# A change to a kernel

A Trainium2 kernel in Tile for eight cores. Each change is traced through the code before it is run; then its result is given, and at the end why.

## The inputs

From the reference program:

~~~python
kernel_name = 'mk_metaformer_d1_conv_nhwc256_r2_0e5ce5'
~~~

The reference program's inputs, by name, type and shape, before any split over the cores:

~~~text
x: bfloat16 [1, 192, 192, 128]
L0_conv_l_pair: bfloat16 [1, 192, 192, 128]
L0_conv_protein_pair: bfloat16 [1, 192, 192, 128]
L0_conv_inter_pair: bfloat16 [1, 192, 192, 128]
L0_conv_z_mask: bfloat16 [1, 192, 192]
L0_conv_ln_g: bfloat16 [128]
L0_conv_ln_b: bfloat16 [128]
L0_conv_lnc_g: bfloat16 [64]
L0_conv_lnc_b: bfloat16 [64]
L0_conv_Wg1: bfloat16 [128, 64]
L0_conv_bg1: bfloat16 [64]
L0_conv_Wg2: bfloat16 [128, 64]
L0_conv_bg2: bfloat16 [64]
L0_conv_Wg3: bfloat16 [128, 64]
L0_conv_bg3: bfloat16 [64]
L0_conv_W1: bfloat16 [128, 64]
L0_conv_b1: bfloat16 [64]
L0_conv_W2: bfloat16 [128, 64]
L0_conv_b2: bfloat16 [64]
L0_conv_W3: bfloat16 [128, 64]
L0_conv_b3: bfloat16 [64]
L0_conv_Wend: bfloat16 [128, 128]
L0_conv_bend: bfloat16 [128]
L0_conv_Wsum: bfloat16 [64, 128]
L0_conv_bsum: bfloat16 [128]
L0_ffn_Wr: bfloat16 [128, 8]
L0_ffn_br: bfloat16 [8]
L0_ffn_W1: bfloat16 [8, 128, 256]
L0_ffn_b1: bfloat16 [8, 256]
L0_ffn_W2: bfloat16 [8, 256, 128]
L0_ffn_b2: bfloat16 [8, 128]
L0_ffn_gamma: bfloat16 [128]
L0_ffn_beta: bfloat16 [128]
~~~

## The kernel

This version passes the check below. Parts that the changes do not touch are left out, as marked.

~~~python
import concourse.bass as bass
import concourse.tile as tile
from concourse import mybir
from concourse.libnrt import PhysicalAddress, logical_to_physical_core_id
from concourse.kernels.custom_comms.operand import get_peer_info
from concourse.masks import make_identity
A = mybir.ActivationFunctionType
ALU = mybir.AluOpType
AX = mybir.AxisListType
BF = mybir.dt.bfloat16
F32 = mybir.dt.float32
I32 = mybir.dt.int32
RG = [list(range(8))]
MAGIC = float(0x5F3759DF)
NTOK = 192 * 192
CAP = 5760.0
def input_shard_spec():
    s = ("core_a", "core_b", "hbm")
    return {
        "x": (None, s, None, None),
        "L0_conv_inter_pair": (None, s, None, None),
        "L0_conv_z_mask": (None, s, None),
        "L0_conv_l_pair": (None, None, s, None),
        "L0_conv_protein_pair": (None, None, s, None),
    }
def kernel(tc, ins, outs):
    nc = tc.nc
    V, S, P, T, SP = nc.vector, nc.scalar, nc.gpsimd, nc.tensor, nc.sync
# ... lines 29 to 34 left out
    ):
        mm_cm = tc.psum_pool(name="mm", bufs=3)
        mmp = mm_cm.__enter__()
        wk = tc.sbuf_pool(name="work", bufs=2)
        wk_cm, wk = wk, wk.__enter__()
        sm_cm = tc.psum_pool(name="small", bufs=1)
        smp = sm_cm.__enter__()
        bank = smp.tile([128, 512], F32, name="bank")
        bank_bc = bank[:, 0:384].bitcast(BF)
        bank_st = bank[:, 384:456].rearrange("p (a s) -> p a s", s=2)
        def mm(n=128, name="mm"):
            return mmp.tile([128, 2, 512], F32, name=name, tag="mm")
        ones = cst.tile([128, 128], BF, name="ones")
# ... lines 48 to 51 left out
        ident = cst.tile([128, 128], BF, name="ident")
# ... lines 53 to 57 left out
        def load_row(v, u, nm):
            t = big.tile([128, 2, 6, 128], BF, name=nm, offset=[32768, 96832, 99904][u])
            SP.dma_start(
                out=t[:], in_=v[1536 * u:1536 * u + 1536, :].rearrange("(h p a) c -> p h a c", h=2, p=128)
            )
            return t
        def load_col(v, u, nm, perm):
            t = wk.tile([96, 2, 8, 128], BF, name=nm, tag="nat", bufs=4)
            if perm:
                for hi in range(2):
                    SP.dma_start(out=t[:, hi], in_=v[:, 8 * u:8 * u + 8, :].rearrange(
                        "(a h b) k c -> h a b k c", h=2, b=4)[hi])
                return t
            SP.dma_start(out=t[:], in_=v[:, 8 * u:8 * u + 8, :].rearrange("(i p) k c -> p i k c", p=96))
            return t
        ET = mybir.EngineType
        x_nat = []
        for u in range(3):
            t = wk.tile([128, 2, 6, 128], BF, name=f"x_nat{u}", tag="nat", bufs=4)
# ... lines 77 to 81 left out
        wraw = big.tile([128, 512], BF, name="wraw", offset=53760)
        w_order = ["Wg1", "W1", "Wg2", "W2", "Wg3", "W3", "Wend"]
        def load_w(n, eng):
            w = ins["L0_conv_" + n]
            pos = 64 * w_order.index(n)
            eng.dma_start(out=wraw[:, pos:pos + w.shape[1]], in_=w[:, :])
        for n in w_order[4:]:
            load_w(n, S)
        bt = cst.tile([8, 128], BF, name="bt")
        gt = cst.tile([4, 128], BF, name="gt")
# ... lines 92 to 102 left out
        inv = cst.tile([128, 1], BF, name="inv")
        V.memset(inv[:], 1.0 / 128)
        ind2 = cst.tile([128, 2], BF, name="ind2")
# ... lines 106 to 108 left out
        warm = cst.tile([128, 8], F32, name="warm")
        S.activation(warm[:, 0:1], inv[:], A.Sigmoid)
        cmat = cst.tile([128, 128], BF, name="cmat")
        V.tensor_scalar(cmat[:], ident[:], 1.0 / 128, None, ALU.subtract)
        cmat64 = cst.tile([64, 64], BF, name="cmat64")
        V.tensor_scalar(cmat64[:], ident[0:64, 0:64], 1.0 / 64, None, ALU.subtract)
        def tr_tile(name, big_slot=False):
            if big_slot:
                return mm(name=name)[:, 0, :].bitcast(BF)
            return smp.tile([128, 1024], BF, name=name, tag="tr", bufs=1)[:]
        lncol = cst.tile([128, 4], F32, name="lncol")
        lnb = cst.tile([128, 2], BF, name="lnb")
        wscl = big.tile([128, 512], BF, name="wscl", offset=54784)
        wc = cst.tile([128, 512], BF, name="wc")
        colb = cst.tile([128, 8], F32, name="colb")
        wss = cst.tile([64, 128], BF, name="wss")
        wsc = cst.tile([128, 128], BF, name="wsc")
        wsraw = cst.tile([64, 128], BF, name="wsraw")
        m_hc = big.tile([128, 3, 768], BF, name="m_hc", offset=49152)
        def load_masks():
            SP.dma_start(out=wsraw[:], in_=ins["L0_conv_Wsum"][:, :])
            for h in range(2):
                SP.dma_start(
                    out=m_hc[64 * h:64 * h + 64],
                    in_=ins["L0_conv_z_mask"][:, :, :].rearrange(
                        "b (u h k) s -> h b u (k s)", u=3, h=2)[h].to_broadcast([64, 3, 768]))
        def prep_a():
            pc = mm(name="pc")[:, 0, :]
            T.matmul(pc[:, 0:4], gt[:], ident[0:4, 0:4], start=True, stop=True)
            V.tensor_copy(lncol[:, 0:2], pc[:, 0:2])
            V.tensor_copy(lncol[0:64, 2:4], pc[0:64, 2:4])
            V.tensor_copy(lnb[:, 0:1], pc[:, 1:2])
            V.tensor_copy(lnb[0:64, 1:2], pc[0:64, 3:4])
            V.tensor_scalar(wscl[:], wraw[:], lncol[:, 0:1], 0.375, ALU.mult, ALU.mult)
            V.tensor_scalar(wss[:], wsraw[:], lncol[0:64, 2:3], None, ALU.mult)
        def prep_b():
            pw = mm(name="pw")
            T.matmul(pw[:, 0, :], cmat[:], wscl[:], start=True, stop=True)
            for h in range(2):
                T.matmul(pw[64 * h:64 * h + 64, 1, 0:128], cmat64[:], wss[:], start=True, stop=True)
            V.tensor_copy(wc[:], pw[:, 0, :])
            V.tensor_copy(wsc[:], pw[:, 1, 0:128])
        def prep_c():
            pm = mm(name="pb")
            pb = pm[:, 0, :]
            T.matmul(pb[:, 0:8], bt[:], ident[0:8, 0:8], start=True, stop=False)
            for j in range(6):
                for h in range(2):
                    T.matmul(pb[64 * h:64 * h + 64, j:j + 1], wraw[:, 64 * j:64 * j + 64], lnb[:, 0:1],
                             start=False, stop=False)
            T.matmul(pb[:, 6:7], wraw[:, 384:512], lnb[:, 0:1], start=False, stop=False)
            T.matmul(pb[:, 7:8], wsraw[:], lnb[0:64, 1:2], start=False, stop=True)
            V.tensor_copy(colb[:], pb[:, 0:8])
        def newton_steps(m, e2, n, dst, eps, gain=1.0):
            m2 = wk.tile([128, 64], F32, name="nwm2", tag="nwm2", bufs=2)[:, :n]
            v = wk.tile([128, 64], F32, name="nwv", tag="nwv", bufs=3)[:, :n]
            y = wk.tile([128, 64], F32, name="nwy", tag="nwy", bufs=2)[:, :n]
            t = wk.tile([128, 64], F32, name="nwt", tag="nwt", bufs=2)[:, :n]
            w = wk.tile([128, 64], F32, name="nww", tag="nww", bufs=2)[:, :n]
            return [
                lambda: S.activation(m2, m, A.Square),
                lambda: V.scalar_tensor_tensor(v, e2, eps, m2, ALU.add, ALU.subtract),
            ] + rsqrt_steps(v, y, t, w, dst, gain)
        def rsqrt_steps(v, y, t, w, dst, gain=1.0):
            steps = [
                lambda: V.tensor_scalar(y.bitcast(I32), v.bitcast(I32), -0.5, MAGIC, ALU.mult, ALU.add),
                lambda: V.scalar_tensor_tensor(t, y, 1.0, y, ALU.mult, ALU.mult),
                lambda: V.tensor_tensor(t, t, v, ALU.mult),
                lambda: V.scalar_tensor_tensor(w, t, -10.0 / 3, t, ALU.add, ALU.mult),
            ]
            if gain == 1.0:
                return steps + [lambda: V.scalar_tensor_tensor(dst, w, 5.0, y, ALU.add, ALU.mult)]
            return steps + [lambda: V.tensor_scalar(w, w, 5.0, gain, ALU.add, ALU.mult),
                            lambda: V.tensor_tensor(dst, w, y, ALU.mult)]
        def rstd_act(m, e2, n, dst, eps):
            m2 = wk.tile([128, 64], F32, name="nwm2", tag="nwm2", bufs=2)[:, :n]
            v = wk.tile([128, 64], F32, name="nwv", tag="nwv", bufs=3)[:, :n]
            S.activation(m2, m, A.Square)
            V.scalar_tensor_tensor(v, e2, eps, m2, ALU.add, ALU.subtract)
            S.activation(m2, v, A.Sqrt)
            with nc.allow_low_precision(reason="the factor is used in bf16"):
                V.reciprocal(dst, m2)
        GX = (1.0 + 1e-5) ** -0.5
        EX = 1e-11 / (1.0 + 1e-5)
        def bcast(rs, h, name, spare=False):
            bc = tr_tile(name)[:, 0:768] if spare else bank_bc
            for a in range(6):
                T.transpose(bc[:, 128 * a:128 * a + 128], rs[:, h, a:a + 1].to_broadcast([128, 128]), ident[:])
            return bc
        queue = []
        values = []
        def main_op():
            if queue:
                queue.pop(0)()
        def gate(xs, gi, vi, dst, at=False):
            G = mm(name="G")
            for j in range(2):
                for h in range(2):
                    c0 = 768 * h + 384 * j
                    T.matmul(G[64 * h:64 * h + 64, j, 0:384], wc[:, 64 * gi:64 * gi + 64], xs[:, c0:c0 + 384],
                             start=True, stop=True)
            sg = wk.tile([128, 2, 384], BF, name="sg", tag="sg", bufs=3)
            S.activation(sg[:], G[:, :, 0:384], A.Sigmoid, bias=colb[:, gi:gi + 1])
            def value():
                W = mm(name="Vv")
                for j in range(2):
                    for h in range(2):
                        c0 = 768 * h + 384 * j
                        T.matmul(W[64 * h:64 * h + 64, j, 0:384], wc[:, 64 * vi:64 * vi + 64], xs[:, c0:c0 + 384],
                                 start=True, stop=True)
                if at:
                    V.scalar_tensor_tensor(dst.rearrange("p (t j a) -> p j a t", a=3, j=2),
                                           W[:, :, 0:384].rearrange("p j (a t) -> p j a t", a=3), colb[:, vi:vi + 1],
                                           sg[:].rearrange("p j (a t) -> p j a t", a=3), ALU.add, ALU.mult)
                else:
                    V.scalar_tensor_tensor(dst.rearrange("p (j n) -> p j n", j=2), W[:, :, 0:384], colb[:, vi:vi + 1],
                                           sg[:], ALU.add, ALU.mult)
                main_op()
            values.append(value)
        d_ab1 = big.tile([96, 2, 8, 192], BF, name="d_ab1", offset=0)
        d_ab2 = big.tile([96, 2, 8, 192], BF, name="d_ab2", offset=6144)
        d_pp = big.tile([96, 2, 8, 192], BF, name="d_pp", offset=12288)
        d_lp = big.tile([96, 2, 8, 192], BF, name="d_lp", offset=18432)
        recv = big.tile([128, 12, 192], BF, name="recv", offset=73728)
        ssum = big.tile([9, 8], F32, name="ssum", offset=96768)
        shared = [d_ab1, d_ab2, d_pp, d_lp, recv, ssum]
        with tc.collective(replica_groups=RG, shared_outs=[t[:] for t in shared], sems=7) as cc:
            sems = cc.sems
            xraw = big.tile([128, 6, 768], BF, name="xraw", offset=78336)
            xs_x = big.tile([128, 24 * 192], BF, name="xs_x", offset=58368)
            s_ab1 = wk.tile([128, 3, 768], BF, name="s_ab1", tag="s_gate", bufs=2)
            s_ab2 = big.tile([128, 3, 768], BF, name="s_ab2", offset=24576)
            abip = big.tile([128, 3, 768], BF, name="abip", offset=67584)
            gm = big.tile([128, 6, 768], BF, name="gm", offset=87552)
            s_g = {"ab1": s_ab1}
            nats, raws, rss, xss, sts, items, later = {}, {}, {}, {}, {}, [], []
            def load(t, u):
                if t == 0:
                    return x_nat[u]
                return load_col((lpv, ppv)[t - 1], u, f"nat{t}_{u}", t == 2)
            def stage_a(i):
# ... lines 250 to 252 left out
                if t in (0, 3):
                    tiles, pt = [nat[:, h, a] for a in range(6)], 128
                else:
                    tiles, pt = [nat[:, i2, 4 * h + k if t == 2 else 2 * k + h] for k in range(4) for i2 in range(2)], 96
                for a, tl in enumerate(tiles):
                    T.transpose(tr[:, a * pt:(a + 1) * pt], tl, ident[:pt, :pt])
                warm_tr(tr, 4 if i < 6 else 6 if i < LAG else 0)
                if t == 3:
                    if h == 0:
                        xss[t, u] = wk.tile([128, 1536], BF, name="xs_i", tag="nat", bufs=4)[:]
                    raw = xss[t, u][:, 768 * h:768 * h + 768]
                    if h == 1:
                        idle.append(lambda: g_ip(u))
                else:
                    raw = xraw[:, 2 * u + h] if t == 0 else wk.tile([128, 768], BF, name="rawc", tag="rawc", bufs=13)[:]
                    raws[i] = raw
                cp = V.tensor_copy if i == 1 else S.copy
                if t == 3:
                    (S.copy if h else V.tensor_copy)(raw, tr[:, 0:768])
                elif pt == 128:
                    cp(raw.rearrange("p (t a) -> p t a", a=6), tr[:, 0:768].rearrange("p (a t) -> p t a", a=6))
                else:
                    cp(raw, tr[:, 0:768])
                return tr
            def warm_tr(tr, n):
                for k in range(n):
                    T.transpose(tr[:, 768 + 128 * (k % 2):896 + 128 * (k % 2)], ident[:], ident[:])
            nops, pops, lazy = [], [], []
            def natural_ops():
                s6 = wk.tile([128, 36, 6], F32, name="ns6", tag="ns6", bufs=1)
                d, w, v, y, t, rs = [wk.tile([128, 36], F32, name=m, tag=m, bufs=1) for m in
                                     ("nsd", "nsw", "nsv", "nsy", "nst", "nsr")]
                def col(c):
                    return nats[3, c // 12][:, c // 6 % 2, c % 6]
                nops.extend([lambda c=c: V.bn_stats(s6[:, c], col(c)) for c in range(36)])
                nops.extend([
                    lambda: V.tensor_tensor(d[:], s6[:, :, 1], s6[:, :, 4], ALU.subtract),
                    lambda: V.scalar_tensor_tensor(w[:], s6[:, :, 2], 128 * 1e-5, s6[:, :, 5], ALU.add, ALU.add),
                    lambda: V.scalar_tensor_tensor(y[:], d[:], 0.25, d[:], ALU.mult, ALU.mult),
                    lambda: V.scalar_tensor_tensor(v[:], w[:], 1.0 / 128, y[:], ALU.mult, ALU.add),
                ] + rsqrt_steps(v[:], y[:], t[:], w[:], rs[:]))
                nops.extend([lambda c=c: V.tensor_scalar(col(c), col(c), rs[:, c:c + 1], None, ALU.mult)
                             for c in range(18)])
                pops.extend([lambda k=k: P.tensor_tensor(
                    nats[3, k // 2][:, k % 2], nats[3, k // 2][:, k % 2],
                    rs[:, 6 * k:6 * k + 6].unsqueeze(2).to_broadcast([128, 6, 128]), ALU.mult) for k in range(3, 6)])
            def natural(i):
                for ops, n in ((nops, slot_n.get(i, 0)), (pops, int(i in (16, 17, 18)))):
                    for f in ops[:n]:
                        f()
                    del ops[:n]
            sqs = {}
            def stage_sq(i):
                sqs[i] = wk.tile([128, 768], BF, name="sq", tag="sq", bufs=4)
                if i in (10, 12, 15, 17):
                    S.activation(sqs[i][:], raws[i], A.Square)
                elif i in (7, 9, 11, 13):
                    P.tensor_tensor(sqs[i][:], raws[i], raws[i], ALU.mult)
                else:
                    V.tensor_tensor(sqs[i][:], raws[i], raws[i], ALU.mult)
                for _ in range(4 if i < LAG else 1):
                    main_op()
            def stage_st(i):
# ... lines 316 to 322 left out
                if i % 6 == 5:
                    rss[t] = wk.tile([128, 6, 6], BF, name="rs", tag="rs", bufs=2)
                    steps = newton_steps(sts[t][:, :, 0], sts[t][:, :, 1], 36,
                                         rss[t][:].rearrange("p b a -> p (b a)"),
                                         EX if t == 0 else 1e-5, GX if t == 0 else 1.0)
                    steps[0]()
                    steps[1]()
                    queue.extend(steps[2:])
            def stage_b(i, late):
                t, u, h = i // 6, i % 6 // 2, i % 2
                while i % 6 == 0 and queue:
                    main_op()
                if h == 0:
                    xss[t, u] = (xs_x[:, 1536 * u:1536 * u + 1536] if t == 0 else
                                 wk.tile([128, 1536], BF, name="xs", tag="xs_c", bufs=2)[:])
                bc = bcast(rss[t], 2 * u + h, "bc", late and h == 1)
                V.tensor_tensor(xss[t, u][:, 768 * h:768 * h + 768], raws[i], bc, ALU.mult)
                main_op()
                if h == 1:
                    items.extend(stage_c(t, u))
            def send_units(dst, src, u, sem):
                n = 0
                for h in range(2):
                    n += cc.remote_dma_broadcast_einops(
                        dst[32 * u:32 * u + 32, h],
                        src[64 * h:64 * h + 64, u].rearrange("c (k n) -> c k n", k=4),
                        remote_sem=sem, rearrange="R (S c) k n -> S (R k) c n")
                return n
            tot = {1: 0, 2: 0, 0: 0}
            def g_ab1(u):
                ab1 = wk.tile([128, 768], BF, name="ab1", tag="ab1", bufs=2)
                gate(xss[0, u], 0, 1, ab1[:])
                def mask():
                    P.tensor_tensor(s_ab1[:, u], ab1[:], m_hc[:, u], ALU.mult)
                    tot[0] += send_units(d_ab1, s_ab1, u, sems[0])
                    if u == 2:
                        cc.wait_inc(sems[0], tot[0], acquire=[d_ab1[:]])
                later.append(mask)
            def g_ab2(u):
                ab2 = wk.tile([128, 768], BF, name="ab2", tag="ab1", bufs=2)
                gate(xss[0, u], 2, 3, ab2[:])
                def mask():
                    P.tensor_tensor(s_ab2[:, u], ab2[:], m_hc[:, u], ALU.mult)
                    if u == 2:
                        n = 0
                        for h in range(2):
                            n += cc.remote_dma_broadcast_einops(
                                d_ab2[:, h], s_ab2[64 * h:64 * h + 64].rearrange("c u (k n) -> c (u k) n", k=4),
                                remote_sem=sems[1], rearrange="R (S c) k n -> S (R k) c n")
                        cc.wait_inc(sems[1], n, acquire=[d_ab2[:]])
                later.append(mask)
            def g_col(t, u):
                if u == 0:
                    s_g[t] = wk.tile([128, 3, 768], BF, name=f"s_c{t}", tag="s_gate", bufs=2)
                dst, sem = (d_lp, sems[3]) if t == 1 else (d_pp, sems[2])
                gate(xss[t, u], 0 if t == 1 else 2, 1 if t == 1 else 3, s_g[t][:, u])
                def send():
                    if t == 2:
                        tot[t] += send_units(dst, s_g[t], u, sem)
                    elif u == 2:
                        for h in range(2):
                            tot[t] += cc.remote_dma_broadcast_einops(
                                dst[:, h], s_g[t][64 * h:64 * h + 64].rearrange("c u (k n) -> c (u k) n", k=4),
                                remote_sem=sem, rearrange="R (S c) k n -> S (R k) c n")
                    if u == 2:
                        cc.wait_inc(sem, tot[t], acquire=[dst[:]])
                later.append(send)
            def g_ab3(u):
                ab3 = wk.tile([128, 768], BF, name="ab3", tag="ab1", bufs=2)
                gate(xss[0, u], 4, 5, ab3[:])
                later.append(lambda: P.tensor_tensor(abip[:, u], ab3[:], m_hc[:, u], ALU.mult))
            def g_ip(u):
                gip = wk.tile([128, 768], BF, name="gip", tag="gip", bufs=2)
                gate(xss[3, u], 0, 1, gip[:], True)
                later.append(lambda: (V if u else P).tensor_tensor(abip[:, u], abip[:, u], gip[:], ALU.mult))
            def g_e(b):
                E = mm(name="E")
                for j in range(2):
                    c0 = 768 * b + 384 * j
                    T.matmul(E[:, j, 0:384], wc[:, 384:512], xs_x[:, c0:c0 + 384], start=True, stop=True)
                S.activation(gm[:, b].rearrange("p (j n) -> p j n", j=2), E[:, :, 0:384], A.Sigmoid,
                             bias=colb[:, 6:7])
                lazy.append(lambda: P.tensor_tensor(gm[:, b], gm[:, b], maskB[:, 768 * b:768 * b + 768], ALU.mult))
            def stage_c(t, u):
                if t == 0:
                    return [lambda: g_ab1(u), lambda: g_ab2(u)]
                if t == 3:
                    return [lambda: g_ip(u)]
                return [lambda: g_col(t, u)]
            neg = cst.tile([128, 9], BF, name="neg")
            pws = []
            def ffn_prep_a():
                V.memset(wr_raw[:, 8:9], 1.0 / 128)
                V.memset(neg[:], 0.0)
                V.memset(neg[:, 8:9], -1.0)
                P.iota(tie[:], pattern=[[1, 8]], base=0, channel_multiplier=0, allow_small_or_imprecise_dtypes=True)
                P.iota(iot[:], pattern=[[0, 1]], base=0, channel_multiplier=1, allow_small_or_imprecise_dtypes=True)
            def ffn_prep_b():
                pw1 = tr_tile("pw1").bitcast(F32)
                T.matmul(pw1[:, 0:16], b1raw[:], ident[0:16, 0:16], start=True, stop=True)
                T.matmul(pw1[0:9, 16:24], neg[:], wr_raw[:, 0:8], start=True, stop=False)
                T.matmul(pw1[0:9, 16:24], ident[0:8, 0:9], ident[0:8, 0:8], start=False, stop=True)
                T.matmul(pw1[:, 128:256], ones[0:1, :], rows2[:, 0:128], start=True, stop=True)
                T.matmul(pw1[:, 264:265], rows2[:, 128:256], ones[0:1, 0:1], start=True, stop=True)
                T.matmul(pw1[:, 256:264], ones[0:1, :], rows2[:, 256:264], start=True, stop=True)
                pws.append(pw1)
            def ffn_prep_c():
                pw1 = pws[0]
# ... lines 431 to 436 left out
                b2m = cst.tile([8, 1], F32, name="b2m")
                V.tensor_reduce(b2m[:], b2raw[:], AX.X, ALU.add)
                V.tensor_scalar(b2m[:], b2m[:], 1.0 / 128, None, ALU.mult)
                for j in range(4):
                    V.tensor_scalar(b2c[:, j], b2raw[:], b2m[:, 0:1], None, ALU.subtract)
            def w1_prep(*qs):
                for q in qs:
                    pq = tr_tile("pq", True).bitcast(F32)
                    T.matmul(pq, cmat[:], w1raw[:].rearrange("p e f -> p (e f)")[:, 512 * q:512 * q + 512],
                             start=True, stop=True)
                    (V.tensor_copy if q > 1 else S.copy)(w1c[:, 512 * q:512 * q + 512], pq)
            w1raw = w2raw = None
            def ffn_loads_a():
                SP.dma_start(out=maskB[:], in_=ins["L0_conv_z_mask"][:, :, :].rearrange("b r s -> b (r s)").to_broadcast([128, 4608]))
                SP.dma_start(out=b1raw[:], in_=ins["L0_ffn_b1"][:, :].rearrange("e (h f) -> (e h) f", h=2))
                SP.dma_start(out=b2raw[:], in_=ins["L0_ffn_b2"][:, :])
                SP.dma_start(out=wr_raw[:, 0:8], in_=ins["L0_ffn_Wr"][:, :])
                SP.dma_start(out=rows2[:, 0:128], in_=ins["L0_ffn_gamma"][:].unsqueeze(0))
                SP.dma_start(out=rows2[:, 128:256], in_=ins["L0_ffn_beta"][:].unsqueeze(0))
                SP.dma_start(out=rows2[:, 256:264], in_=ins["L0_ffn_br"][:].unsqueeze(0))
            def ffn_loads():
                nonlocal w1raw, w2raw
                w1raw = big.tile([128, 8, 256], BF, name="w1raw", offset=24576)
                SP.dma_start(out=w1raw[:], in_=ins["L0_ffn_W1"][:, :, :].rearrange("e d f -> d e f"))
                w2raw = big.tile([128, 8, 2, 128], BF, name="w2raw", offset=28672)
                SP.dma_start(out=w2raw[:], in_=ins["L0_ffn_W2"][:, :, :].rearrange("e (h f) d -> f e h d", h=2))
            b1raw = cst.tile([16, 128], BF, name="b1raw")
            b2raw = cst.tile([8, 128], BF, name="b2raw")
            wr_raw = cst.tile([128, 9], BF, name="wr_raw")
            rows2 = cst.tile([1, 264], BF, name="rows2")
            maskB = cst.tile([128, 24 * 192], BF, name="maskB")
            w1c = big.tile([128, 8 * 256], BF, name="w1c", offset=105472)
            w2c = big.tile([128, 16, 128], BF, name="w2c", offset=109568)
            tie = cst.tile([128, 8], F32, name="tie")
            iot = cst.tile([8, 1], F32, name="iot")
            b2c = cst.tile([8, 4, 128], BF, name="b2c")
            b1c = cst.tile([128, 16], F32, name="b1c")
            rmat = cst.tile([9, 8], F32, name="rmat")
            gammaB = cst.tile([128, 128], F32, name="gammaB")
            brB = cst.tile([128, 8], F32, name="brB")
            betac = cst.tile([128, 1], F32, name="betac")
            e_ab2 = big.tile([96, 2, 16, 96], BF, name="e_ab2", offset=36864)
            blk = big.tile([96, 2, 8, 192], BF, name="blk", offset=43008)
            w2mean = cst.tile([128, 16], F32, name="w2mean")
            def w2_mean(q):
                V.tensor_reduce(w2mean[:, 4 * q:4 * q + 4], w2raw[:].rearrange("p e h d -> p (e h) d")[:, 4 * q:4 * q + 4],
                                AX.X, ALU.add)
            def einsum(k):
                hi, cg = k // 2, k % 2
                B = mm(name="B")
                for cq in range(4):
                    c = 4 * cg + cq
                    o = B[0:96, cq // 2, (cq % 2) * 192:(cq % 2) * 192 + 192]
                    for hk in range(2):
                        T.matmul(o, e_ab2[:, hk, 2 * c + hi], d_lp[:, hk, c], start=hk == 0, stop=False)
                    for hk in range(2):
                        T.matmul(o, d_pp[:, hk, c, 96 * hi:96 * hi + 96], d_ab1[:, hk, c],
                                 start=False, stop=hk == 1)
                dst = blk[:, hi, 4 * cg:4 * cg + 4].rearrange("p (j c) n -> p j (c n)", j=2)
                S.copy(dst[:, 0], B[0:96, 0, 0:384])
                V.tensor_copy(dst[:, 1], B[0:96, 1, 0:384])
                if cg == 0:
                    return
# ... lines 500 to 504 left out
            def ab2_in(q):
                sh, g = q // 2, q % 2
                tr = tr_tile("tre", True)
                for k in range(8):
                    c, hi = 4 * g + k // 2, k % 2
                    T.transpose(tr[0:96, 96 * k:96 * k + 96],
                                d_ab2[:, hi, c].rearrange("p (m s) -> p s m", s=2)[:, sh], ident[0:96, 0:96])
                dst = e_ab2[:, sh, 8 * g:8 * g + 8].rearrange("p f n -> p (f n)")
                S.copy(dst, tr[0:96, 0:768])
            idle = [lambda u=u: g_ab3(u) for u in range(3)]
            es_ = [lambda b=b: g_e(b) for b in range(6)]
            extra = es_[:4] + [lambda: None] + [lambda q=q: ab2_in(q) for q in range(4)] + [lambda: None] * 7 + es_[4:]
            LAG = 11
            slot_b = {j + LAG + (j >= 6): [j] for j in range(12)}
            slot_b.update({24: [12, 13], 25: [14, 15], 26: [16, 17]})
            slot_st = {}
            for j in range(18):
                slot_st.setdefault(j + (3 if j < 9 else 2), []).append(j)
            slot_n = {3: 1, 4: 1, 5: 2, 6: 2, 7: 1, 8: 1, 9: 5, 10: 8, 11: 5, 12: 5, 13: 5, 14: 11, 15: 4, 16: 4, 17: 4, 18: 4, 19: 2}
            prep = {3: load_masks, 6: prep_a, 7: prep_b, 10: prep_c, 16: ffn_loads_a, 18: ffn_loads, 20: ffn_prep_a,
                    27: ffn_prep_b, 28: ffn_prep_c}
            order_cm = tc.manual_schedule(engines={ET.PE, ET.Activation, ET.DVE, ET.Pool, ET.SP})
            order_cm.__enter__()
            if True:
                for u in range(3):
                    nats[0, u] = x_nat[u]
                nats[1, 0] = load(1, 0)
                for n in w_order[:4]:
                    load_w(n, SP)
                i = 0
                natural_ops()
                while i < 33 or items or idle or later or queue or values or extra or lazy:
                    now, later = later, []
                    ready, items[:] = items[:], []
                    if i % 2 == 0 and 8 <= i + 6 < 18:
                        nats[(i + 6) // 6, (i + 6) % 6 // 2] = load((i + 6) // 6, (i + 6) % 6 // 2)
                    if i in (0, 2, 4):
                        u = i // 2
                        nats[3, u] = load_row(ipv, u, f"ip_nat{u}")
                    if 0 <= i - 1 < 18:
                        stage_sq(i - 1)
                    for j in slot_b.get(i, ()):
                        stage_b(j, i >= 24)
                    while values:
                        values.pop(0)()
                    for f in now:
                        f()
                    if i >= 21 and lazy:
                        lazy.pop(0)()
                    natural(i)
                    tr = None
# ... lines 556 to 559 left out
                    if ready:
                        ready.pop(0)()
                    elif idle and (0, 2) in xss and i > LAG + 6 and not 29 <= i < 33:
                        idle.pop(0)()
                    for j in slot_st.get(i, ()):
                        stage_st(j)
                    if 10 <= i < 18:
                        warm_tr(tr, {10: 22, 11: 8, 12: 8, 13: 8, 14: 8, 15: 6, 16: 4, 17: 3}[i])
                    if i >= 17 and extra:
                        extra.pop(0)()
                    if 29 <= i < 33:
                        einsum(i - 29)
                    if 28 <= i < 32:
                        w2_mean(i - 28)
                    if i >= 18:
                        main_op()
                        main_op()
                    items[:0] = ready
                    i += 1
                w1_prep(0, 1, 2, 3)
                S.activation(warm[:, 1:2], warm[:, 0:1], A.Sqrt)
                pz = mm(name="pz")
                for k in range(28):
                    T.matmul(pz[:, 0, 0:128], ones[:], ident[:], start=True, stop=True)
                V.tensor_scalar(w2mean[:], w2mean[:], 1.0 / 128, None, ALU.mult)
                P.tensor_tensor(w2c[:], w2raw[:].rearrange("p e h d -> p (e h) d"),
                                w2mean[:].unsqueeze(2).to_broadcast([128, 16, 128]), ALU.subtract)
            wk_cm.__exit__(None, None, None)
            wk_cm = tc.sbuf_pool(name="work2", bufs=2, reuse_waits="tile")
            wk = wk_cm.__enter__()
            x1, xs1, x1b = [None] * 6, [None] * 6, [None] * 6
            tb = smp.tile([128, 1024], BF, name="tb", tag="tr", bufs=1)
            lgt = tb[:].bitcast(F32)[0:9, 0:384]
            spare = tb[:].bitcast(F32)[:, 384:512]
            lsum = cst.tile([9, 1], F32, name="lsum")
            def busy_pe(n, src=None):
                for k in range(n):
                    T.matmul(spare, ones[:], (ident if src is None else src)[:, 0:128], start=True, stop=True)
            tl = {}
            def t_bs(u):
                Bs = wk.tile([128, 768], BF, name="Bs", tag="Bs", bufs=3)
                V.tensor_tensor(Bs[:], recv[:, 4 * u:4 * u + 4].rearrange("p i j -> p (i j)"), abip[:, u], ALU.add)
                tl["Bs", u] = Bs
            def t_bq(u):
                Bs = tl["Bs", u]
                Bq = wk.tile([128, 768], BF, name="Bq", tag="sq", bufs=3)
                if u != 1:
                    V.tensor_tensor(Bq[:], Bs[:], Bs[:], ALU.mult)
                else:
                    S.activation(Bq[:], Bs[:], A.Square)
                tl["Bq", u] = Bq
            def t_st(u):
                Bs, Bq = tl["Bs", u], tl["Bq", u]
                st = bank[:, 384 + 24 * u:408 + 24 * u].rearrange("p (s a h) -> p s a h", s=2, h=2)
                for a in range(6):
                    T.matmul(st[:, 0, a, :], Bs[:, 128 * a:128 * a + 128], ind2[:], start=True, stop=True)
                    T.matmul(st[:, 1, a, :], Bq[:, 128 * a:128 * a + 128], ind2[:], start=True, stop=True)
            def t_r1(u0, u1, between=()):
                n = u1 - u0
                st = bank[:, 384 + 24 * u0:384 + 24 * u1].rearrange("p (u s a) -> p u s a", u=n, s=2)
                rbm, m2, v = [wk.tile([128, n, 12], t, name=f"{m}{u0}", bufs=1)
                              for m, t in (("rbm", BF), ("rm2", F32), ("rv", F32))]
                S.activation(m2[:], st[:, :, 0], A.Square)
                V.scalar_tensor_tensor(v[:], st[:, :, 1], 1e-5, m2[:], ALU.add, ALU.subtract)
                for g, *b in between:
                    g(*b)
                S.activation(m2[:], v[:], A.Sqrt)
                with nc.allow_low_precision(reason="the factor is used in bf16"):
                    V.reciprocal(rbm[:], m2[:])
                for k in range(n):
                    tl["rbm", u0 + k] = rbm[:, k].rearrange("p (a h) -> p a h", h=2)
            def t_bn(*units):
                bcs = mm(name="bcB")
                for k, u in enumerate(units):
                    rbm, bc = tl["rbm", u], bcs[:, k, :].bitcast(BF)[:, 0:768]
                    for a in range(6):
                        for h in range(2):
                            T.transpose(bc[64 * h:64 * h + 64, 128 * a:128 * a + 128],
                                        rbm[:, a, h:h + 1].to_broadcast([128, 64]), ident[:])
                for k, u in enumerate(units):
                    tl["bc", u] = bcs[:, k, :].bitcast(BF)[:, 0:768]
            def t_bnv(u):
                Bn = wk.tile([128, 768], BF, name="Bn", tag="Bn", bufs=3)
                V.tensor_tensor(Bn[:], tl["Bs", u][:], tl["bc", u], ALU.mult)
                tl["Bn", u] = Bn
            def t_p2(u, h):
                hs = slice(64 * h, 64 * h + 64)
                P2 = mm(name="P2")
                for j in range(2):
                    T.matmul(P2[:, j, 0:384], wsc[hs], tl["Bn", u][hs, 384 * j:384 * j + 384], start=True, stop=True)
                t1 = wk.tile([128, 768], BF, name="t1", tag="t1", bufs=3)
                S.activation(t1[:].rearrange("p (j n) -> p j n", j=2), P2[:, :, 0:384], A.Identity,
                             bias=colb[:, 7:8])
                tl["t", u, h] = t1
            def t_x1(u, h):
                b = 2 * u + h
                tmp = wk.tile([128, 768], BF, name="tmp", tag="tmp", bufs=2)
                V.tensor_tensor(tmp[:], tl["t", u, h][:], gm[:, b], ALU.mult)
                x1[b] = wk.tile([128, 768], BF, name=f"x1_{b}", bufs=1)
                V.tensor_tensor(x1[b][:], tmp[:], xraw[:, b], ALU.add)
            def t_sq(u, h):
                sq1 = wk.tile([128, 768], BF, name="sq1", tag="sq", bufs=3)
                S.activation(sq1[:], x1[2 * u + h][:], A.Square)
                tl["sq", u, h] = sq1
            def t_st2(u, h):
                b = 2 * u + h
                if h == 0:
                    tl["st2", u] = bank[:, 456 + 24 * (u % 2):480 + 24 * (u % 2)].rearrange("p (a s) -> p a s", s=2)
                st2 = tl["st2", u]
                for a in range(6):
                    T.matmul(st2[:, 6 * h + a, 0:1], x1[b][:, 128 * a:128 * a + 128], inv[:], start=True, stop=True)
                    T.matmul(st2[:, 6 * h + a, 1:2], tl["sq", u, h][:, 128 * a:128 * a + 128], inv[:], start=True, stop=True)
            def t_r2(u):
                st2 = tl["st2", u]
                r1 = wk.tile([128, 2, 6], BF, name="r1", tag="rs", bufs=3)
                rstd_act(st2[:, :, 0], st2[:, :, 1], 12, r1[:].rearrange("p h a -> p (h a)"), 1e-5)
                tl["r", u] = r1
            def t_xs(u):
                bcs = mm(name="bcB")
                for h in range(2):
                    bc1 = bcs[:, h, :].bitcast(BF)[:, 0:768]
                    for a in range(6):
                        T.transpose(bc1[:, 128 * a:128 * a + 128], tl["r", u][:, h, a:a + 1].to_broadcast([128, 128]), ident[:])
                for h in range(2):
                    b = 2 * u + h
                    xs1[b] = wk.tile([128, 768], BF, name=f"xs1_{b}", bufs=1)
                    V.tensor_tensor(xs1[b][:], x1[b][:], bcs[:, h, :].bitcast(BF)[:, 0:768], ALU.mult)
            def t_lg(b):
                for j in range(12):
                    T.matmul(lgt[:, 64 * b:64 * b + 64], wr_raw[:], xs1[b][:, 64 * j:64 * j + 64],
                             start=j == 0, stop=j == 11)
            def x1_tr(b):
                Xp = mm(name="Xp")[:, 0, :].bitcast(BF)
                for q in range(6):
                    T.transpose(Xp[:, 128 * q:128 * q + 128], tl["x1e", b][:].rearrange("p (t a) -> p a t", a=6)[:, q], ident[:])
                tl["Xp", b] = Xp
            def x1_ev(b, cp):
                x1b[b] = wk.tile([128, 768], BF, name=f"x1b{b}", bufs=1)
                cp(x1b[b][:], tl["Xp", b][:, 0:768])
            def x1_out(b):
                x1_tr(b)
                x1_ev(b, S.copy)
            def x1_beta(b, eng):
                x1e = wk.tile([128, 768], BF, name="x1e", tag="x1e", bufs=5)
                eng.tensor_scalar(x1e[:], x1[b][:], betac[:, 0:1], None, ALU.add)
                tl["x1e", b] = x1e
            def t_busy(n):
                for k in range(n):
                    T.matmul(pz[:, 0, 0:128], ones[:], ident[:], start=True, stop=True)
            def exp_table():
                S.activation(warm[0:9, 2:3], warm[0:9, 0:1], A.Exp, scale=0.0)
            for f, *a in [
                (t_bs, 0), (t_bq, 0), (t_busy, 10), (t_bs, 1), (t_st, 0), (t_bs, 2), (t_r1, 0, 1, [(t_bq, 2)]), (t_bq, 1), (t_busy, 12),
                (t_bn, 0), (t_bnv, 0), (t_st, 1), (t_st, 2), (t_r1, 1, 3), (t_p2, 0, 0), (t_p2, 0, 1), (busy_pe, 6),
                (t_bn, 1, 2), (busy_pe, 14), (t_x1, 0, 0), (t_sq, 0, 0), (x1_beta, 0, P), (t_bnv, 1), (t_p2, 1, 0), (t_x1, 0, 1), (t_sq, 0, 1), (t_bnv, 2),
                (busy_pe, 8), (t_st2, 0, 0), (t_p2, 1, 1), (t_x1, 1, 0), (busy_pe, 8), (t_st2, 0, 1), (t_r2, 0), (t_sq, 1, 0), (x1_beta, 1, P),
                (t_p2, 2, 0), (busy_pe, 10), (t_x1, 1, 1), (t_sq, 1, 1), (t_xs, 0), (t_st2, 1, 0), (t_p2, 2, 1), (t_x1, 2, 0),
                (busy_pe, 12), (t_st2, 1, 1), (t_r2, 1), (x1_beta, 2, P), (t_sq, 2, 0), (t_x1, 2, 1), (t_sq, 2, 1), (t_lg, 0), (t_xs, 1), (t_st2, 2, 0),
                (t_lg, 1), (busy_pe, 4), (t_st2, 2, 1), (t_r2, 2), (exp_table,), (x1_out, 0), (t_lg, 2), (t_lg, 3), (x1_beta, 3, P), (t_xs, 2),
                (busy_pe, 8), (t_lg, 4), (t_lg, 5), (x1_out, 1), (busy_pe, 8),
            ]:
                f(*a)
            V.tensor_reduce(lsum[:], lgt, AX.X, ALU.add)
            n = cc.remote_dma_broadcast_einops(ssum[:], lsum[:], remote_sem=sems[6], repeat="R p c -> S p (R c)")
            cc.wait_inc(sems[6], n, acquire=[ssum[:]])
# ... lines 725 to 730 left out
            stot = cst.tile([9, 1], F32, name="stot")
            V.tensor_reduce(stot[:], ssum[:], AX.X, ALU.add)
            lg = bank[:, 480:488]
            T.matmul(lg, stot[:].to_broadcast([9, 128]), rmat[:], start=True, stop=True)
            busy_pe(40)
            sm = cst.tile([128, 64], F32, name="sm")
            lgs = sm[:, 0:8]
            V.tensor_tensor(lgs, lg, brB[:], ALU.add)
            mx8 = sm[:, 8:16]
            rw = sm[:, 16:24]
            mxx = cst.tile([128, 1], F32, name="mxx")
            V.tensor_reduce(mxx[:], lgs, AX.X, ALU.max, negate=True)
            ss = cst.tile([128, 2], F32, name="ss")
            x1_ev(5, S.copy)
            S.activation(rw, lgs, A.Exp, bias=mxx[:], accum_out=ss[:, 0:1])
            S.activation(warm[:, 3:4], warm[:, 0:1], A.Gelu)
# ... lines 747 to 751 left out
            idx = cst.tile([128, 8], mybir.dt.uint32, name="idx")
            V.max_index(out=idx[:], in_max=mx8, in_values=rw)
            tw = cst.tile([128, 8], F32, name="tw")
            V.tensor_scalar(tw[:, 0:1], mx8[:, 0:1], -0.5, None, ALU.mult)
            w1s = cst.tile([128, 2, 256], BF, name="w1s")
            w2s = cst.tile([128, 2, 256], BF, name="w2s")
            b1s = cst.tile([128, 2, 2], F32, name="b1s")
            fetch = [(V, V.value_load(idx[0:1, 0:1], min_val=0, max_val=7)), (P, P.value_load(idx[0:1, 1:2], min_val=0, max_val=7))]
            for k, (eng, e) in enumerate(fetch):
                eng.tensor_copy(w1s[:, k], w1c[:].rearrange("p (e f) -> p e f", e=8)[:, bass.ds(e, 1), :].rearrange("p o f -> p (o f)"))
                eng.tensor_copy(b1s[:, k], b1c[:].rearrange("p (e h) -> p e h", h=2)[:, bass.ds(e, 1), :].rearrange("p o f -> p (o f)"))
            S.activation(sm[:, 48:56], mx8, A.Tanh, bias=tw[:, 0:1], scale=0.5)
            V.tensor_scalar(sm[:, 48:56], sm[:, 48:56], -1.0, 1.0, ALU.mult, ALU.add)
            V.reciprocal(sm[:, 48:56], sm[:, 48:56])
            V.tensor_reduce(tw[:, 1:2], sm[:, 48:56], AX.X, ALU.add)
            V.tensor_tensor(tw[:, 5:6], sm[:, 49:50], sm[:, 48:49], ALU.subtract)
            V.tensor_scalar(tw[:, 1:2], tw[:, 1:2], -4.0, 2.0, ALU.add, ALU.mult)
            V.reciprocal(tw[:, 4:5], tw[:, 1:2])
            idf = cst.tile([128, 2], F32, name="idf")
            V.tensor_copy(idf[:], idx[:, 0:2])
            wd2 = cst.tile([8, 3], F32, name="wd2")
# ... lines 773 to 775 left out
            def mix():
                S.activation(tw[:, 6:7], tw[:, 5:6], A.Tanh, scale=tw[:, 4:5])
                V.tensor_scalar(tw[:, 2:3], tw[:, 6:7], -0.5, 0.5, ALU.mult, ALU.add)
                V.tensor_scalar(tw[:, 3:4], tw[:, 6:7], 0.5, 0.5, ALU.mult, ALU.add)
                V.tensor_scalar(wd2[:, 2:3], wd2[:, 0:1], tw[0:8, 2:3], None, ALU.mult)
                def w2_mix(k):
                    V.tensor_scalar(w2s[:, k], w2c[:].rearrange("p (e h) d -> p e (h d)", h=2)[:, bass.ds(es[k], 1), :].rearrange("p o f -> p (o f)"),
                                    tw[:, 2 + k:3 + k], None, ALU.mult)
                w2_mix(0)
                V.scalar_tensor_tensor(wd[:], wd2[:, 1:2], tw[0:8, 3:4], wd2[:, 2:3], ALU.mult, ALU.add)
                w2_mix(1)
            wd = cst.tile([8, 1], BF, name="wd")
# ... lines 788 to 790 left out
            pf = h_cm.__enter__().tile([128, 4096], F32, name="pf")
            ot = [big.tile([128, 6, 128], BF, name=f"ot{b}", offset=78336 + 1536 * b) for b in range(6)]
# ... lines 793 to 797 left out
            junk = wk.tile([128, 128], BF, name="junk", bufs=1)
            def width(k):
                return sum(q1 - q0 for _, q0, q1 in pieces[k])
            def hidden(k, f):
                nonlocal hn
                n = 128 * width(k)
                H = pf[:, 512 * (hn % 3):512 * (hn % 3) + n]
# ... lines 805 to 810 left out
                ht = wk.tile([128, 4, 128], BF, name=f"ht{f}", tag=f"ht{f}", bufs=3)
                S.activation(ht[:].rearrange("p a t -> p (a t)")[:, 0:n], H, A.Gelu, bias=b1f[:, f:f + 1])
                hts[k, f] = ht
            def second(k, lo, hi):
                n = width(k)
                U = pf[:, 1536 + 512 * (k % 4):2048 + 512 * (k % 4)].rearrange("p (a c) -> p a c", c=128)
# ... lines 817 to 826 left out
            def second_by_rows(k):
                n = width(k)
                U = pf[:, 1536 + 512 * (k % 4):2048 + 512 * (k % 4)].rearrange("p (a c) -> p a c", c=128)
                us[k] = U
                cols = [(b, q) for b, q0, q1 in pieces[k] for q in range(q0, q1)]
                T.matmul(U[:, 0:n], wd[:].to_broadcast([8, 128]), b2c[:, 0:n], start=True, stop=False)
                for a, (b, q) in enumerate(cols):
                    T.matmul(U[:, a], xs1[b][:].rearrange("p (t a) -> p a t", a=6)[:, q], cmat[:], start=False, stop=False)
                for f in range(4):
                    for a in range(n):
                        T.matmul(U[:, a], hts[k, f][:, a], w2f[:, 128 * f:128 * f + 128], start=False,
                                 stop=f == 3 and a == n - 1)
# ... lines 839 to 843 left out
            def squares(k):
                g, o = place[k]
                for a in range(width(k)):
                    if o + a >= shared[g]:
                        break
                    if o + a == 0:
                        sqs[g] = wk.tile([128, 4], F32, name="sq4", tag="sq4", bufs=3)
                    S.activation(junk[:], us[k][:, a], A.Square, accum_out=sqs[g][:, o + a:o + a + 1])
            def stats(k):
                g, o = place[k]
                if o == 0:
                    s6s[g] = wk.tile([128, 8, 6], F32, name="s6", tag="s6", bufs=2)
                return [lambda a=a: V.bn_stats(s6s[g][:, o + a], us[k][:, a]) for a in range(width(k))
                        if o + a >= shared[g]]
            def chain(g):
                nq, s6 = sum(width(k) for k in groups[g]), s6s[g]
                d = wk.tile([128, 16], F32, name="dd", tag="dd", bufs=2)
                v, y, t, w = [wk.tile([128, 64], F32, name=m, tag=m, bufs=2)[:, :nq] for m in ("fv", "fy", "ft", "fw")]
                rf = wk.tile([128, 8], F32, name="rf", tag="rf", bufs=3)
# ... lines 863 to 871 left out
            def final(k):
                z = wk.tile([128, 4, 128], BF, name="z", tag="z", bufs=2)
                ops = [
                    lambda a=a: V.scalar_tensor_tensor(z[:, a], us[k][:, a], fin[k][:, a:a + 1], gammaB[:], ALU.mult, ALU.mult)
                    for a in range(width(k))
                ]
                o = 0
                for b, q0, q1 in pieces[k]:
                    ops.append(lambda b=b, q0=q0, q1=q1, o=o: V.tensor_tensor(
                        ot[b][:, q0:q1], z[:, o:o + q1 - q0], x1b[b][:].rearrange("p (a c) -> p a c", c=128)[:, q0:q1], ALU.add))
                    o += q1 - q0
                return ops
            def run(*lists):
                lists = [list(x) for x in lists]
                while any(lists):
                    for x in lists:
                        if x:
                            x.pop(0)()
# ... lines 890 to 907 left out
                def idle_pe(n):
                    for j in range(n):
                        T.matmul(pf[:, 3584:3712], ones[:], ident[:], start=True, stop=True)
# ... lines 911 to 925 left out
        alls = [big.tile([128, 8, 768], BF, name=f"all{k}", offset=12288 * k) for k in range(6)]
# ... lines 927 to 933 left out
                def core(q):
                    return PhysicalAddress.from_phys(logical_to_physical_core_id(t0 + q, arm.node_id_4),
                                                     node_id=arm.node_id_4)
# ... lines 937 to 958 left out
~~~

## The check

Each version is built for the chip and then run in the instruction-level simulator with its race detector on. The run must end, and the outputs must be finite and agree with the reference within bounds. A version can fail by a data race, a semaphore race, a deadlock, NaN or inf, wrong values, a read of memory that it has not written, or a refusal by the build. The simulator fills memory that was never written with NaN and refuses most reads of bytes that still belong to an earlier tile. Tile gives a tile its slot at its first write; tiles of one tag take their slots in the order in which the code first writes them, while other ready work may be reordered; a deadlock over slots is found when the kernel is built.

## Change 1, to the kernel above

~~~diff
--- before.py
+++ after.py
@@ -200,14 +200,15 @@
         def main_op():
             if queue:
                 queue.pop(0)()
-        def gate(xs, gi, vi, dst, at=False):
+        def gate(xs, gi, vi, dst, at=False, sg=None, defer=None):
             G = mm(name="G")
             for j in range(2):
                 for h in range(2):
                     c0 = 768 * h + 384 * j
                     T.matmul(G[64 * h:64 * h + 64, j, 0:384], wc[:, 64 * gi:64 * gi + 64], xs[:, c0:c0 + 384],
                              start=True, stop=True)
-            sg = wk.tile([128, 2, 384], BF, name="sg", tag="sg", bufs=3)
+            if sg is None:
+                sg = wk.tile([128, 2, 384], BF, name="sg", tag="sg", bufs=3)
             S.activation(sg[:], G[:, :, 0:384], A.Sigmoid, bias=colb[:, gi:gi + 1])
             def value():
                 W = mm(name="Vv")
@@ -216,7 +217,11 @@
                         c0 = 768 * h + 384 * j
                         T.matmul(W[64 * h:64 * h + 64, j, 0:384], wc[:, 64 * vi:64 * vi + 64], xs[:, c0:c0 + 384],
                                  start=True, stop=True)
-                if at:
+                if defer is not None:
+                    defer.append(lambda: V.scalar_tensor_tensor(
+                        dst.rearrange("p (t j a) -> p j a t", a=3, j=2), W[:, :, 0:384].rearrange("p j (a t) -> p j a t", a=3),
+                        colb[:, vi:vi + 1], sg[:].rearrange("p j (a t) -> p j a t", a=3), ALU.add, ALU.mult))
+                elif at:
                     V.scalar_tensor_tensor(dst.rearrange("p (t j a) -> p j a t", a=3, j=2),
                                            W[:, :, 0:384].rearrange("p j (a t) -> p j a t", a=3), colb[:, vi:vi + 1],
                                            sg[:].rearrange("p j (a t) -> p j a t", a=3), ALU.add, ALU.mult)
@@ -277,7 +282,7 @@
             def warm_tr(tr, n):
                 for k in range(n):
                     T.transpose(tr[:, 768 + 128 * (k % 2):896 + 128 * (k % 2)], ident[:], ident[:])
-            nops, pops, lazy = [], [], []
+            nops, pops, lazy, defer = [], [], [], []
             def natural_ops():
                 s6 = wk.tile([128, 36, 6], F32, name="ns6", tag="ns6", bufs=1)
                 d, w, v, y, t, rs = [wk.tile([128, 36], F32, name=m, tag=m, bufs=1) for m in
@@ -392,8 +397,13 @@
                 gate(xss[0, u], 4, 5, ab3[:])
                 later.append(lambda: P.tensor_tensor(abip[:, u], ab3[:], m_hc[:, u], ALU.mult))
             def g_ip(u):
-                gip = wk.tile([128, 768], BF, name="gip", tag="gip", bufs=2)
-                gate(xss[3, u], 0, 1, gip[:], True)
+                if u < 2:
+                    gip = wk.tile([128, 768], BF, name="gip", tag="gip", bufs=2)
+                    gate(xss[3, u], 0, 1, gip[:], True)
+                else:
+                    gip = big.tile([128, 768], BF, name="gip2", offset=36864)
+                    sg2 = big.tile([128, 2, 384], BF, name="sg2", offset=38400)
+                    gate(xss[3, u], 0, 1, gip[:], True, sg2, defer)
                 later.append(lambda: (V if u else P).tensor_tensor(abip[:, u], abip[:, u], gip[:], ALU.mult))
             def g_e(b):
                 E = mm(name="E")
@@ -444,7 +454,7 @@
                     pq = tr_tile("pq", True).bitcast(F32)
                     T.matmul(pq, cmat[:], w1raw[:].rearrange("p e f -> p (e f)")[:, 512 * q:512 * q + 512],
                              start=True, stop=True)
-                    (V.tensor_copy if q > 1 else S.copy)(w1c[:, 512 * q:512 * q + 512], pq)
+                    S.copy(w1c[:, 512 * q:512 * q + 512], pq)
             w1raw = w2raw = None
             def ffn_loads_a():
                 SP.dma_start(out=maskB[:], in_=ins["L0_conv_z_mask"][:, :, :].rearrange("b r s -> b (r s)").to_broadcast([128, 4608]))
@@ -533,7 +543,7 @@
                     load_w(n, SP)
                 i = 0
                 natural_ops()
-                while i < 33 or items or idle or later or queue or values or extra or lazy:
+                while i < 35:
                     now, later = later, []
                     ready, items[:] = items[:], []
                     if i % 2 == 0 and 8 <= i + 6 < 18:
@@ -576,7 +586,10 @@
                         main_op()
                     items[:0] = ready
                     i += 1
-                w1_prep(0, 1, 2, 3)
+                assert not (items or idle or queue or extra)
+                for f in values + lazy:
+                    f()
+                w1_prep(0, 1)
                 S.activation(warm[:, 1:2], warm[:, 0:1], A.Sqrt)
                 pz = mm(name="pz")
                 for k in range(28):
@@ -596,6 +609,9 @@
                 for k in range(n):
                     T.matmul(spare, ones[:], (ident if src is None else src)[:, 0:128], start=True, stop=True)
             tl = {}
+            def t_ip():
+                for f in defer + later:
+                    f()
             def t_bs(u):
                 Bs = wk.tile([128, 768], BF, name="Bs", tag="Bs", bufs=3)
                 V.tensor_tensor(Bs[:], recv[:, 4 * u:4 * u + 4].rearrange("p i j -> p (i j)"), abip[:, u], ALU.add)
@@ -709,7 +725,7 @@
             def exp_table():
                 S.activation(warm[0:9, 2:3], warm[0:9, 0:1], A.Exp, scale=0.0)
             for f, *a in [
-                (t_bs, 0), (t_bq, 0), (t_busy, 10), (t_bs, 1), (t_st, 0), (t_bs, 2), (t_r1, 0, 1, [(t_bq, 2)]), (t_bq, 1), (t_busy, 12),
+                (t_bs, 0), (t_bq, 0), (t_ip,), (t_busy, 10), (t_bs, 1), (t_st, 0), (t_bs, 2), (t_r1, 0, 1, [(t_bq, 2)]), (t_bq, 1), (w1_prep, 2, 3), (t_busy, 12),
                 (t_bn, 0), (t_bnv, 0), (t_st, 1), (t_st, 2), (t_r1, 1, 3), (t_p2, 0, 0), (t_p2, 0, 1), (busy_pe, 6),
                 (t_bn, 1, 2), (busy_pe, 14), (t_x1, 0, 0), (t_sq, 0, 0), (x1_beta, 0, P), (t_bnv, 1), (t_p2, 1, 0), (t_x1, 0, 1), (t_sq, 0, 1), (t_bnv, 2),
                 (busy_pe, 8), (t_st2, 0, 0), (t_p2, 1, 1), (t_x1, 1, 0), (busy_pe, 8), (t_st2, 0, 1), (t_r2, 0), (t_sq, 1, 0), (x1_beta, 1, P),
~~~

### Trace

1. Hunks in order.
 - `gate` gains `sg=None, defer=None`; `sg` comes from tag "sg" only if none is passed.
 - `value()` may append its VectorE op to `defer` instead of issuing it.
 - A new list `defer`.
 - `g_ip(2)` uses `gip2` (big, 36864) and `sg2` (big, 38400) in place of tags "gip" and "sg".
 - `w1_prep` evacuates always with `S.copy`.
 - The loop becomes `while i < 35`; after it come an assert, `values + lazy`, and `w1_prep(0, 1)`.
 - New `t_ip` runs `defer + later`.
 - The tail list gains `(t_ip,)` after `(t_bq, 0)` and `(w1_prep, 2, 3)` before `(t_busy, 12)`.

2. Does the fixed trip count leave work behind? `stage_b(j)` runs at i=11..16 for j=0..5, at 18..23 for j=6..11, then in pairs at 24, 25 and 26. An item added in trip i is ready in trip i+1, since `ready` is copied at the top.
 - i=12 adds ab1(0) and ab2(0), popped at 13 and 14.
 - i=14 adds ab1(1) and ab2(1), popped at 15 and 16.
 - i=16 adds ab1(2) and ab2(2), popped at 17 and 18.
 - i=19, 21 and 23 add col(1,0..2), popped at 20, 22 and 24.
 - i=24, 25 and 26 add col(2,0..2), popped at 25, 26 and 27.

 `items` is empty after 27.

3. `idle` starts with three g_ab3. `idle.append(lambda: g_ip(u))` in `stage_a` adds g_ip(0..2). The call line of `stage_a` is left out; its index serves t=3 for 18..23, so the three appends fit 19, 21 and 23. Idle pops need an empty `ready`, i > 17 and not 29..32. That gives 19, 21 and 23 for g_ab3, 28 for g_ip(0), 33 for g_ip(1) and 34 for g_ip(2). So `idle` is empty at the assert, with g_ip(2) in the very last trip.

4. `extra` holds 4+1+4+7+2 = 18 entries, popped at i=17..34, which is 18 trips. It ends empty. `queue` gets its last steps from `stage_st(17)` at i=19 and loses at least two per trip from i=18, so it is empty long before 34. The assert holds.

5. Could the `later` product of g_ip(2) run before the deferred gate? Had g_ip(2) run at i=33, trip 34 would run `now` before `t_ip` and read an unwritten `gip2`. Step 3 puts it at 34. Trip 34 begins by taking g_ip(1)'s entry, whose value is issued by `values.pop(0)()` before `for f in now`. When the loop ends, `later` holds only the product for u=2, and `values` only value(2). `values + lazy` issues the W matmuls and appends one op to `defer`; `t_ip` then runs `defer` first and `later` second. The order is right.

6. `lazy`: g_e(0..3) at 17..20 drain at 21..24. g_e(4) at 33 drains at 34. g_e(5) at 34 remains and is run by `values + lazy`. So `gm[:, 5]` is still masked exactly once.

7. Lifetime of what the deferred op reads. It reads `W` (mm), `colb` (cst) and `sg2` (big), and writes `gip2` (big). The work pool is exited before `t_ip`, but `xss[3, 2]`, a work tile, is read only by the W matmuls, which are issued inside `for f in values + lazy`. The product touches `abip`, `gip2` and nothing of work. Moving `gip` and `sg` into big is what closes this.

8. Bytes. `gip2` is 768·2 = 1536 B, 36864..38400; `sg2` is 2·384·2 = 1536 B, 38400..39936. `e_ab2` spans 36864..43008 (2·16·96·2 = 6144). Is it still read? `T.matmul(o, e_ab2[:, hk, 2 * c + hi], ...)` runs in `einsum` at i=29..32; its last writer is `ab2_in` at i=22..25. `sg2` is first written at i=34 and `gip2` in `t_ip`, both after, and Tile orders the first write behind the release of e_ab2. `blk` starts at 43008, clear. No shared buffer covers the range: d_lp ends at 24576 and recv starts at 73728, so no peer writes there. `alls[3]` covers it later, after the tail; `abip`, read still later by `t_bs(2)`, lies under `alls[5]`, so the new reads are not the last ones that later phase must respect.

9. PSUM slots of "mm" (three of two banks). First-write order: G(ip2), E(5), W, pq0, pq1, pz. W now lives until `t_ip`. pq0 and pq1 need the slots of G and E, freed by their sigmoids. pz either takes a slot freed by `S.copy`, or, if slots rotate, waits for W. In the latter case, can the release of W wait on pz? VectorE before the deferred op has the `w2mean` scaling, `t_bs(0)` and `t_bq(0)`; none reads anything TensorE makes after pz. So PE would only idle, with no cycle.

10. Then pq2 and pq3 are taken while pz is live up to `(t_busy, 12)`. One slot belongs to pz and two remain, W having been released. ScalarE order is pq0, pq1, sqrt warm, the `t_r1` ops, `t_bq(1)`, pq2, pq3. The `t_r1(0, 1)` ops need `t_st(0)`, which precedes pq2 on PE; `t_bq(1)` needs `t_bs(1)`, which is on VectorE after `t_ip`. After both copies, `t_bn` takes further slots, pz being finished. No cycle appears.

11. Is `w1c` whole before its read? `w1_prep(2, 3)` writes columns 1024..2047 from `w1raw` (24576..28672), which no printed tile overwrites before `alls`. The read in `fetch` follows the tail list. ScalarE reading fp32 PSUM and writing bf16 SBUF is legal, and the Trainium skill's PSUM page allows that engine PSUM reads; TensorE meanwhile writes other banks, and Tile orders same-bank pairs.

12. Legality of the deferred op: VectorE with one PSUM input `W`, an SBUF `sg2` and the [128,1] `colb`, which meets the PSUM page's limit of one tensor input from PSUM. Shapes match the old branch. All start at partition 0, so no quadrant difference.

13. Consumers of `abip`: `t_bs(0)` before `t_ip` reads only slice 0, finished by g_ip(0)'s product at i=29. `t_bs(1)` reads slice 1, finished at i=34. `t_bs(2)` comes after `t_ip`. `t_bq` does not touch `abip`.

14. Weighing: no fault was found. The riskiest new access is the read of `gip2` by the leftover product. It is closed by g_ip(2) falling at i=34 and by `for f in defer + later`. Next is W held across pz, closed by the VectorE order in step 9. The forecast is that the check passes; the residual doubt is the slot handling and the lines left out.

Verdict before the run: it passes the check (chance of passing: 88 in 100).

### Result

The version passed the check.

## Why change 1 passed

A near version deadlocked:

~~~text
concourse.bass_interp.DeadlockException: Deadlock detected!
Core 0, ins I-1641, BassTilePoolBoundary (release boundary of pool work) from kernel.py::590 deadlocked waiting for instruction I-1656, InstTensorScalarPtr from kernel.py::220 to complete in instruction I-1641
Core 0, ins I-1641, BassTilePoolBoundary (release boundary of pool work) from kernel.py::590 deadlocked waiting for instruction I-1657, InstTensorTensor from kernel.py::397 to complete in instruction I-1641
Core 0, ins I-1641, BassTilePoolBoundary (release boundary of pool work) from kernel.py::590 deadlocked waiting for instruction I-5071, BassTileRelease from test.py::541 to start in instruction I-1641
[cut]
~~~

From that version to this one (the hunks that bear on the fault; 2 others are left out):

~~~diff
--- before.py
+++ after.py
@@ -208,5 +208,6 @@
                     T.matmul(G[64 * h:64 * h + 64, j, 0:384], wc[:, 64 * gi:64 * gi + 64], xs[:, c0:c0 + 384],
                              start=True, stop=True)
-            sg = wk.tile([128, 2, 384], BF, name="sg", tag="sg", bufs=3)
+            if sg is None:
+                sg = wk.tile([128, 2, 384], BF, name="sg", tag="sg", bufs=3)
             S.activation(sg[:], G[:, :, 0:384], A.Sigmoid, bias=colb[:, gi:gi + 1])
             def value():
@@ -217,5 +218,9 @@
                         T.matmul(W[64 * h:64 * h + 64, j, 0:384], wc[:, 64 * vi:64 * vi + 64], xs[:, c0:c0 + 384],
                                  start=True, stop=True)
-                if at:
+                if defer is not None:
+                    defer.append(lambda: V.scalar_tensor_tensor(
+                        dst.rearrange("p (t j a) -> p j a t", a=3, j=2), W[:, :, 0:384].rearrange("p j (a t) -> p j a t", a=3),
+                        colb[:, vi:vi + 1], sg[:].rearrange("p j (a t) -> p j a t", a=3), ALU.add, ALU.mult))
+                elif at:
                     V.scalar_tensor_tensor(dst.rearrange("p (t j a) -> p j a t", a=3, j=2),
                                            W[:, :, 0:384].rearrange("p j (a t) -> p j a t", a=3), colb[:, vi:vi + 1],
@@ -393,6 +398,11 @@
                 later.append(lambda: P.tensor_tensor(abip[:, u], ab3[:], m_hc[:, u], ALU.mult))
             def g_ip(u):
-                gip = wk.tile([128, 768], BF, name="gip", tag="gip", bufs=2)
-                gate(xss[3, u], 0, 1, gip[:], True)
+                if u < 2:
+                    gip = wk.tile([128, 768], BF, name="gip", tag="gip", bufs=2)
+                    gate(xss[3, u], 0, 1, gip[:], True)
+                else:
+                    gip = big.tile([128, 768], BF, name="gip2", offset=36864)
+                    sg2 = big.tile([128, 2, 384], BF, name="sg2", offset=38400)
+                    gate(xss[3, u], 0, 1, gip[:], True, sg2, defer)
                 later.append(lambda: (V if u else P).tensor_tensor(abip[:, u], abip[:, u], gip[:], ALU.mult))
             def g_e(b):
@@ -578,5 +588,5 @@
                     i += 1
                 assert not (items or idle or queue or extra)
-                for f in lazy:
+                for f in values + lazy:
                     f()
                 w1_prep(0, 1)
@@ -601,5 +611,5 @@
             tl = {}
             def t_ip():
-                for f in values + later:
+                for f in defer + later:
                     f()
             def t_bs(u):
~~~

The change moves the last ip gate's vector work past `wk_cm.__exit__(None, None, None)`, so the danger is a work tile still used after its pool closes.

In the near version `gip` (tag "gip") and `sg` (tag "sg") were always work tiles, and `t_ip` ran `values + later`, so the whole value step came after the exit. Its message says the "release boundary of pool work" waits for an InstTensorScalarPtr and an InstTensorTensor. Counted from the hunk headers, the blamed lines 220 and 397 are the gate's `V.scalar_tensor_tensor` and g_ip's product `V.tensor_tensor(abip[:, u], abip[:, u], gip[:], ALU.mult)`. It also waits for a tile release, whose tile the message does not name. The boundary, I-1641, needs I-1656 and I-1657 finished, as the message says, and both are traced after it; what makes them wait in turn the printed lines do not show, but likely it is `t_bs(0)` and `t_bq(0)`, which first write tiles of `work2` on the closed pool's bytes and stand ahead of the gate's op in VectorE's fixed order: a cycle.

This version cuts every such use. `for f in values + lazy` issues the W matmuls, the last readers of the work tile `xss[3, 2]`, before the exit. The deferred op reads `W` from the mm pool, `colb`, and `sg2`, and writes `gip2`, both made by `big.tile`. Those bytes were `e_ab2`'s, last read by the `einsum` calls at i=29 to 32, before g_ip(2) at i=34.

The trace in hindsight. The forecast was right. Step 7 decided it: it names the exit of the work pool, finds `xss[3, 2]` read only before it, and says moving `gip` and `sg` into big closes the matter; the near version's deadlock confirms that risk. Recounted and holding: `idle` pops at 19, 21, 23, 28, 33, 34; 18 `extra` entries; 36864 to 39936 inside `e_ab2`. One clause is false: step 7 says that `xss[3, 2]` is read only by the W matmuls, but g_ip(2)'s G matmuls read it at i=34 too; they also come before the exit, so the conclusion stands. Step 14 ranks the order of `defer + later` first and W held across pz next, and leaves out the pool boundary, the risk that the near run met. Steps 3 and 8 rest partly on left-out lines of `stage_a` and `einsum`. The pass settles the slot doubts of steps 9 and 10 for the build and simulator only; a chip run is not run.

To carry over. When work is deferred past the exit of a tile pool under a fixed schedule, list every tile the deferred instructions read or write and check that none belongs to that pool.
